# A change to a kernel

A Trainium2 kernel in raw Bass. Each change is traced through the code before it is run; then its result is given, and at the end why.

## The inputs

The reference program's inputs, by name, type and shape:

~~~text
L0_attn_a_hidden_states: float32 [16, 1024, 256]
L0_attn_a_Wq: float32 [256, 256]
L0_attn_a_Wk: float32 [256, 256]
L0_attn_a_Wv: float32 [256, 256]
L0_attn_a_Wb: float32 [256, 4]
L0_attn_a_conv_q_w: float32 [256, 4]
L0_attn_a_conv_k_w: float32 [256, 4]
L0_attn_a_conv_v_w: float32 [256, 4]
L0_attn_a_local_w: float32 [256, 7]
L0_attn_a_mid_w: float32 [256, 25]
L0_attn_a_r_w1: float32 [312, 624]
L0_attn_a_r_b1: float32 [624]
L0_attn_a_r_w2: float32 [624, 16]
L0_attn_a_r_b2: float32 [16]
L0_attn_a_mix_w: float32 [4, 64]
L0_attn_a_onorm_w: float32 [64]
L0_attn_a_Wo: float32 [256, 256]
L0_attn_b_w_qkv: float32 [768, 256]
L0_attn_b_w_out: float32 [256, 256]
L0_ffn_slot_init: float32 [64, 256]
L0_ffn_slot_scale: float32 [64, 1]
L0_ffn_w1: float32 [128, 512]
L0_ffn_b1: float32 [128]
L0_ffn_w2: float32 [64, 128]
L0_ffn_b2: float32 [64]
L0_ffn_gru_wih: float32 [768, 256]
L0_ffn_gru_whh: float32 [768, 256]
L0_ffn_gru_bih: float32 [768]
L0_ffn_gru_bhh: float32 [768]
L0_ffn_wv: float32 [256, 256]
L0_ffn_bv: float32 [256]
L0_ffn_wo: float32 [256, 256]
L0_ffn_bo: float32 [256]
L0_ffn_tau: float32 [1]
~~~

## The kernel

This version passes the check below. Parts that the changes do not touch are left out, as marked.

~~~python
from collections import namedtuple
from contextlib import ExitStack
import numpy as np
import concourse.bass as bass
from concourse import mybir
ALU = mybir.AluOpType
ACT = mybir.ActivationFunctionType
AX = mybir.AxisListType
F32 = mybir.dt.float32
BF16 = mybir.dt.bfloat16
P = 128
SEQS, L, D = 16, 1024, 256
T = L // P
HALVES = D // P
BANK = 512
NB = L // BANK
H, DH = 4, 64
MID, LOCAL = 25, 7
SHIFTS, CG = 4, 32
GROUPS = D // CG
MID_STEPS, LOCAL_STEPS = -(-MID // SHIFTS), -(-LOCAL // SHIFTS)
PAD = SHIFTS * (MID_STEPS - 1)
# ... lines 23 to 25 left out
HC = -(-HID // P)
HLAST = HID - (HC - 1) * P
FLOOR = 0.01
EPS = 1e-5
SLOTS, FH, TOPK = 64, 128, 8
# ... lines 31 to 34 left out
CHUNK = 32
BLOCKS = P // CHUNK
def chain_of(eng, sem):
    count = [0]
    def settle(ins):
        count[0] += 1
        ins.then_inc(sem, 1)
        eng.wait_ge(sem, count[0])
    return settle
def bc(ap, n):
    return ap.unsqueeze(len(ap.shape)).to_broadcast(list(ap.shape) + [n])
def named(kind, **things):
    return namedtuple(kind, things)(**things)
def by_blocks(ap, n):
    return ap[:].rearrange("p t (h n) -> p (t h) n", n=n)
def sems(nc, ctx, prefix, names, common=()):
    own = {n: ctx.enter_context(nc.semaphore(f"{prefix}_{n}")) for n in names.split()}
    return named("Semaphores", **own, **{n: x for n, x in zip(COMMON.split(), common)})
def clear(nc, s):
    nums = sorted(x.num for x in s)
    first = nums[0]
    for here, after in zip(nums, nums[1:] + [None]):
        if after != here + 1:
            nc.sync.sem_clear(range(first, here + 1))
            first = after
def setup(nc, w, k, ps, s, ones_rows):
    with ExitStack() as tmp:
        def sb(name, shape, dt=F32):
            return tmp.enter_context(nc.sbuf_tensor(name, shape, dt))
# ... lines 64 to 86 left out
        with nc.Block() as block:
            @block.sync
            def _(sp):
# ... lines 90 to 122 left out
                for dst, src in loads:
                    dst = dst if isinstance(dst, bass.AP) else dst[:]
                    sp.dma_start(dst, src, allow_slow_non_contiguous=True).then_inc(s.loaded, 16)
# ... lines 126 to 131 left out
            def _(pool):
                nc.gpsimd.memset(mean64[:], 1.0 / SLOTS).then_inc(s.const, 1)
                nc.gpsimd.memset(k.mhalf[:], -0.5).then_inc(s.const, 1)
                nc.gpsimd.memset(k.xn[:, :, D:D + 1], 1.0).then_inc(s.const, 1)
                pool.wait_ge(s.const, 2)
                pool.wait_ge(s.mix_square, 1)
                nc.gpsimd.tensor_tensor(mixv[:, 1, :], mixv[:, 0, :], k.mhalf[:, 0:HALVES], ALU.pow).then_inc(s.mix_square, 1)
                nc.gpsimd.memset(ones[:], 1.0).then_inc(s.const, 1)
# ... lines 140 to 210 left out
def norm_statistics(nc, k, s, settle, x, u):
    pair = slice(2 * u, 2 * u + 2)
    for t in (2 * u, 2 * u + 1):
        last = nc.vector.bn_stats(k.stats[:, t, :], x[:, t, :])
    settle(last)
    for t in (2 * u, 2 * u + 1):
        last = nc.vector.bn_aggr(k.mv[:, t, :], k.stats[:, t, :])
    settle(last)
    nc.vector.tensor_scalar(k.negm[:, pair], k.mv[:, pair, 0], -1.0, None, ALU.mult).then_inc(s.var, 1)
    nc.vector.tensor_scalar(k.vare[:, pair], k.mv[:, pair, 1], EPS, None, ALU.add).then_inc(s.var, 1)
def inverse_deviations(nc, k, s, pool):
    for u in range(T // 2):
        pair = slice(2 * u, 2 * u + 2)
        pool.wait_ge(s.var, 2 * (u + 1))
        nc.gpsimd.tensor_tensor(k.rstd[:, pair], k.vare[:, pair], k.mhalf[:, 0:2], ALU.pow).then_inc(s.rstd, 1)
        pool.wait_ge(s.rstd, 2 * u + 1)
        nc.gpsimd.tensor_tensor(k.shift[:, pair], k.rstd[:, pair], k.negm[:, pair], ALU.mult).then_inc(s.rstd, 1)
# ... lines 228 to 234 left out
def add_with_statistics(nc, k, s, dve, settle, out, base=None):
# ... lines 236 to 240 left out
def keep_warm(nc, k, scratch, n):
    for _ in range(n):
        nc.tensor.matmul(scratch, k.identb[:, 0:P], k.identb[:], start=True, stop=True)
# ... lines 244 to 250 left out
def turn_normed_act(nc, k, ps, s, act):
    for n in range(NB):
        act.wait_ge(s.xn_turned, HALVES * n + 1)
        nc.scalar.activation(k.xnT[:, 0, n * BANK:(n + 1) * BANK], ps[:, 4 + HALVES * n, :], ACT.Copy).then_inc(s.xn0, 1)
def turn_normed_dve(nc, k, ps, s, dve):
    for n in range(NB):
        dve.wait_ge(s.xn_turned, HALVES * n + 2)
        nc.vector.tensor_copy(k.xnT[:, 1, n * BANK:(n + 1) * BANK], ps[:, 4 + HALVES * n + 1, :]).then_inc(s.xn1, 1)
def first_norm(nc, k, ps, s, io):
    with nc.Block() as block:
        @block.scalar
        def _(act):
            for t in range(T):
                act.wait_ge(s.rstd, 2 * (t // 2 + 1))
                normalise_tile(nc, k, k.x0, t).then_inc(s.next_normed, 1)
            turn_normed_act(nc, k, ps, s, act)
        @block.vector
        def _(dve):
            settle = chain_of(dve, s.dve)
            dve.wait_ge(io.loaded, 16)
            for u in range(T // 2):
                norm_statistics(nc, k, s, settle, k.x0, u)
            turn_normed_dve(nc, k, ps, s, dve)
        @block.gpsimd
        def _(pool):
            inverse_deviations(nc, k, s, pool)
        @block.tensor
        def _(pe):
            pe.wait_ge(s.next_normed, T)
            turn_normed_pe(nc, k, ps, s)
    clear(nc, s)
def early_features(m):
    return m.prob[:].rearrange("p n c -> p (n c)").rearrange("p (t f h) -> p t f h", t=T, h=H)
def substitution_tensors(m):
# ... lines 285 to 292 stand in the diff
        rows, solved = slice(j + 1, CHUNK), slice(0, j + 1)
        shape = [P, CHUNK - 1 - j, j + 1]
        settle(nc.vector.tensor_tensor(product[:, rows, solved], X[:, j:j + 1, solved].to_broadcast(shape),
                                       block_a[:, rows, j:j + 1].to_broadcast(shape), ALU.mult))
        last = nc.vector.tensor_tensor(X[:, rows, solved], X[:, rows, solved], product[:, rows, solved], ALU.add)
# ... lines 298 to 313 stand in the diff
            nc.gpsimd.memset(pre[:, :, :, 0:3], 0.0).then_inc(s.padded, 1)
# ... lines 315 to 347 stand in the diff
                for u in range(T // 2):
                    if i == 1:
                        pe.wait_ge(s.tm, u + 1)
                    for j in range(2):
                        for a in range(HALVES):
# ... lines 353 to 366 stand in the diff
                        u = (i * HALVES + a) * NB + n
                        if u >= 4:
                            pe.wait_ge(s.pre, u - 3)
                        for c in range(HALVES):
# ... lines 371 to 407 stand in the diff
                        act.wait_ge(s.proj, u + 1)
                        if i == 2:
                            act.wait_ge(s.conv, a + 1)
                        nc.scalar.activation(pre[:, i % 2, a, 3 + n * BANK:3 + (n + 1) * BANK], ps[:, u % 4, :],
                                             ACT.Copy).then_inc(s.pre, 1)
# ... lines 413 to 461 stand in the diff
                        ins = nc.vector.scalar_tensor_tensor(acc[:, a, :], src[:, j:j + L], k.cw[:, tap, a, j:j + 1],
                                                             acc[:, a, :], ALU.mult, ALU.add)
                        if j < 3:
                            settle(ins)
# ... lines 466 to 594 stand in the diff
    C, HALF = CHUNK, 2 * CHUNK
    B0, B1, B2, B3 = (slice(C * b, C * (b + 1)) for b in range(BLOCKS))
    TOP, LOW = slice(0, HALF), slice(HALF, P)
    KSU, O, ST, KQ, AT_T, L5, L6 = 0, 1, 2, (3, 4), 5, 6, 7
    with ExitStack() as tmp:
        def sb(name, shape):
            return tmp.enter_context(nc.sbuf_tensor(name, shape, F32))
# ... lines 602 to 611 left out
        def bank(b, n, first=0):
# ... lines 613 to 621 left out
        steps = [[step - lag for lag in LAGS] for step in range(T + LAGS[-1])]
        with nc.Block() as block:
            @block.gpsimd
            def _(pool):
                nc.gpsimd.memset(AT5[:], 0.0).then_inc(s.zeroed, 1)
                nc.gpsimd.memset(Z[:], 0.0).then_inc(s.zeroed, 1)
                nc.gpsimd.memset(S[:], 0.0).then_inc(s.zeroed, 1)
                for t0, _, _, _, _, t in steps:
                    if t0 < T:
                        if t0 >= 2:
                            pool.wait_ge(s.summed, t0 - 1)
                        for n, (i, j) in enumerate(((0, 1), (0, 2), (1, 2))):
                            nc.gpsimd.tensor_tensor(squares[:, t0 % 2, 1 + n, :], paths[i][:, t0, :], paths[j][:, t0, :],
                                                    ALU.mult).then_inc(s.products, 1)
                    if t >= 0:
# ... lines 637 to 639 left out
                        for n in range(3):
                            nc.gpsimd.tensor_tensor(with_delta[:, t % 2, 1 + n, :], m.delta_tm[:, t, :], paths[n][:, t, :],
                                                    ALU.mult).then_inc(s.d_products, 1)
            @block.tensor
            def _(pe):
                for t0, t1, t2, t3, t4, t in steps:
                    if t == -1:
                        keep_warm(nc, k, ps[:, O, :], 10)
                    if t >= 0:
# ... lines 649 to 651 left out
                        for h in range(H):
                            rows = slice(DH * (h % 2), DH * (h % 2) + DH)
# ... lines 654 to 691 left out
                    if t >= 0:
                        pe.wait_ge(s.r, t + 1)
                        pe.wait_ge(s.t6, t + 1)
                        for h in range(H):
                            last = nc.tensor.matmul(ps[:, KSU, D + h * DH:D + (h + 1) * DH], TT[:, t, h * P:(h + 1) * P],
                                                    r[:, b, h * DH:(h + 1) * DH], start=False, stop=True,
                                                    skip_group_check=True)
# ... lines 699 to 711 left out
                    if t >= 0:
                        pe.wait_ge(s.u, t + 1)
                        if t < T - 1:
                            for a in range(HALVES):
                                last = nc.tensor.matmul(ps[:, ST, a * P:(a + 1) * P], m.k_tm[:, t, a * P:(a + 1) * P],
                                                        u[:, b, a * P:(a + 1) * P], start=(t == 0 and a == 0), stop=False,
                                                        skip_group_check=True)
                            last.then_inc(s.s_ps, 1)
                        pe.wait_ge(s.attn, 2 * (t + 1))
                        for h in range(H):
                            last = nc.tensor.matmul(ps[:, O, h * DH:(h + 1) * DH], attnT[:, b, h * P:(h + 1) * P],
                                                    u[:, b, h * DH:(h + 1) * DH], start=False, stop=True,
                                                    skip_group_check=True)
# ... lines 725 to 844 left out
def route(nc, k, m, ps, s):
    with ExitStack() as tmp:
        def sb(name, shape):
            return tmp.enter_context(nc.sbuf_tensor(name, shape, F32))
# ... lines 849 to 948 left out
def mix_and_project(nc, k, m, ps, s):
    with ExitStack() as tmp:
        def sb(name, shape):
            return tmp.enter_context(nc.sbuf_tensor(name, shape, F32))
# ... lines 953 to 960 left out
        SUMS = 6
# ... lines 962 to 967 left out
            def _(pool):
                for n in range(NB):
                    cols = slice(n * GN, (n + 1) * GN)
                    pool.wait_ge(s.scale_in, n + 1)
                    nc.gpsimd.tensor_tensor(scale[:, cols], ms[:, cols], k.mhalf[:, 0:GN], ALU.pow).then_inc(s.scale, 1)
                inverse_deviations(nc, k, s, pool)
# ... lines 974 to 992 left out
            def _(act):
                for n in range(NB):
                    for a in range(HALVES):
                        act.wait_ge(s.mixed, HALVES * n + a + 1)
                        nc.scalar.activation(sqT[:, a, half(n)], ps[:, HALVES * n + a, :], ACT.Square,
                                             scale=k.mixc[:, a:a + 1]).then_inc(s.square, 1)
                    for a in range(HALVES):
                        nc.scalar.activation(mT[:, a, half(n)], ps[:, HALVES * n + a, :], ACT.Copy).then_inc(s.kept, 1)
                for n in range(NB):
                    act.wait_ge(s.scale, n + 1)
                    nc.scalar.activation(of(wide, n), bc(scale[:, n * GN:(n + 1) * GN], DH), ACT.Copy).then_inc(s.wide, 1)
                normalise(nc, k, s, act, k.x1)
# ... lines 1005 to 1056 left out
def slot_ffn(nc, k, ps, s, tag, io=None, store=None, load=None):
    with ExitStack() as tmp:
        def sb(name, shape):
            return tmp.enter_context(nc.sbuf_tensor(name, shape, F32))
        hT = sb(f"{tag}_ht", [FH, L])
        lg = sb(f"{tag}_lg", [P, T, SLOTS])
        left = sb(f"{tag}_left", [P, T, SLOTS])
# ... lines 1064 to 1238 left out
            def _(pool):
                inverse_deviations(nc, k, s, pool)
            if store is not None:
                @block.sync
                def _(sp):
                    sp.dma_start(k.x0[:], load).then_inc(io.loaded, 16)
                    for n in range(NB):
                        half = slice(n * (T // NB), (n + 1) * (T // NB))
                        sp.wait_ge(s.x_out, (n + 1) * (T // 2 // NB))
                        sp.dma_start(store[:, half], k.x1[:, half]).then_inc(io.stored, 16)
# ... lines 1249 to 1253 left out
STEPS = [(n, kt) for n in range(NB) for kt in range((n + 1) * (BANK // P))]
NSTEPS = len(STEPS)
# ... lines 1256 to 1292 left out
def softmax_attention(nc, k, ps, s, stacked, ones_rows):
    with ExitStack() as tmp:
        def sb(name, shape, dt=F32):
            return tmp.enter_context(nc.sbuf_tensor(name, shape, dt))
# ... lines 1297 to 1497 left out
        with nc.Block() as block:
            @block.gpsimd
            def _(pool):
                settle = chain_of(pool, s.pool)
                nc.gpsimd.memset(va[:, :, :, AD:AD + 1], 1.0).then_inc(s.const, 1)
                for u in range(2 * HALVES * NB):
                    i, a, n = unit(u)
                    cols = slice(n * BANK, (n + 1) * BANK)
                    pool.wait_ge(s.second, u + 1)
                    nc.gpsimd.tensor_tensor(parts[i][:, 2, a, cols], rest[:, u, :], parts[i][:, 1, a, cols],
                                            ALU.subtract).then_inc(s.third, 1)
                for h in range(AG * NB):
                    split_max_pool(pool, settle, h)
                inverse_deviations(nc, k, s, pool)
            @block.tensor
            def _(pe):
# ... lines 1514 to 1531 left out
                for gs in range(AG * NSTEPS):
                    first, end = max_ops_before(gs), max_ops_before(gs + 1)
# ... lines 1534 to 1578 left out
            def _(act):
                def part(u, which):
# ... lines 1581 to 1604 left out
            def _(dve):
                settle = chain_of(dve, s.dve)
                turn_normed_dve(nc, k, ps, s, dve)
                for u in range(2 * HALVES * NB):
                    i, a, n = unit(u)
                    dve.wait_ge(s.first, u + 1)
# ... lines 1611 to 1638 left out
            def _(sp):
                def stack(g, which, cols, done):
                    a, low = g // 2, (g % 2) * GH * AD
                    sp.wait_ge((s.first, s.second, s.third)[which], done)
# ... lines 1643 to 1648 left out
                def rows(h):
                    g, n = h // NB, h % NB
                    sp.wait_ge(s.ring_out, turn_use(h) + 1)
                    sp.dma_start(qs[NCOMB * AD:QROWS, g % NBUF, :, n * BANK:(n + 1) * BANK],
                                 mrow[:, h % 2, :]).then_inc((s.m_rows0, s.m_rows1)[n], 16)
# ... lines 1654 to 1664 left out
                for which in range(3):
                    stack(2, which, whole, 8)
                rows(2)
                rows(3)
                sp.wait_ge(s.scores, NSTEPS * GH)
                for which in range(3):
                    stack(3, which, whole, 8)
                for h in range(4, AG * NB):
                    rows(h)
        clear(nc, stacked)
        clear(nc, s)
COMMON = "dve var rstd xn_turned xn0 xn1"
SET_OF = {"su": 0, "pc": 0, "lc": 1, "dr": 0, "ro": 1, "mi": 0, "ff": 1, "sa": 0}
# ... lines 1678 to 1685 stand in the diff
    "mi": "part mixed square kept summed scale_in scale wide spread ot out",
    "ff": "h_ps h logits shifted exp alpha gathered at_ps alphat gi git_ps git gates rz_in rz n_in n mem memt_ps memt "
          "values_ps values out x_out next_normed next_turned next_kept",
    "sa": "const ones first second third rest qk_ps v_ps v_out slot_ready slot_free merged split m_turned m_rows0 m_rows1 scores ring_out "
          "sums o_out osb_turned pool stacked_late out turned ot1",
}
def sequence(nc, k, ps, s, stacked, bounce, ones_rows, store, load):
    with ExitStack() as first:
        def sf(name, shape):
            return first.enter_context(nc.sbuf_tensor(name, shape, F32))
        paths = sf("paths", [P, PATHS, T, D])
        m = named(
            "DeltaTensors",
            kT=sf("kT", [P, HALVES, L]), qT=sf("qT", [P, HALVES, L]),
            paths=paths, local_tm=paths[:, 0], mid_tm=paths[:, 1], v_tm=paths[:, 2], delta_tm=paths[:, 3],
            feats=k.xn[:, :, 0:FEATS],
            k_tm=sf("k_tm", [P, T, D]), ev=k.x1,
            beta=sf("beta", [P, T * H]), ss=sf("ss", [P, 2, T * H]),
            rn=sf("rn", [P, 2, T * H]), negd=sf("negd", [P, T * H]), e=sf("e", [P, T * H]),
            prob=sf("prob", [P, T * H, PATHS]))
        with ExitStack() as inner:
            pre = inner.enter_context(nc.sbuf_tensor("pre", [P, 2, HALVES, 3 + L], F32))
# ... lines 1708 to 1715 stand in the diff
    slot_ffn(nc, k, ps, s["ff"], "ffa")
    softmax_attention(nc, k, ps, s["sa"], stacked, ones_rows)
    slot_ffn(nc, k, ps, s["ff"], "ffb", s["io"], store=store, load=load)
def build(nc, w, y):
    with ExitStack() as ctx:
        def sb(name, shape, dt=F32):
            return ctx.enter_context(nc.sbuf_tensor(name, shape, dt))
        ps = ctx.enter_context(nc.psum_tensor("ps", [P, 8, BANK], F32))
        k = named(
            "Constants",
            wq=sb("wq", [P, HALVES, D]), wk=sb("wk", [P, HALVES, D]), wv=sb("wv", [P, HALVES, D]),
            wb=sb("wb", [P, HALVES, H]), cw=sb("cw", [P, 3, HALVES, 4]),
            stack=sb("stack", [P, (MID_STEPS + LOCAL_STEPS) * GROUPS, CG]),
# ... lines 1729 to 1731 left out
            ident=sb("ident", [P, P]), identb=sb("identb", [P, 4 * P], BF16),
            incl=sb("incl", [P, P]),
            causal=sb("causal", [P, P], BF16), causalT=sb("causalT", [P, P], BF16), ones2=sb("ones2", [P, 2]),
            invtau=sb("invtau", [P, 1]), w1x=sb("w1x", [P, HALVES, FH]), w2T=sb("w2T", [FH, SLOTS]),
            b2=sb("b2", [P, SLOTS]), wihT=sb("wihT", [P, HALVES, 3 * D]), hs=sb("hs", [SLOTS, D]),
            hbias=sb("hbias", [FH, 1]), grz=sb("grz", [SLOTS, 2 * D]), hn=sb("hn", [SLOTS, D]),
            bihn=sb("bihn", [SLOTS, D]), wvo=sb("wvo", [P, HALVES, D]), bvo=sb("bvo", [SLOTS, D]),
            wqkvT=sb("wqkvT", [P, HALVES, 3 * D]), woutT=sb("woutT", [P, HALVES, D]),
            mhalf=sb("mhalf", [P, 2 * T * H]),
            x0=sb("x0", [P, T, D]), x1=sb("x1", [P, T, D]), xn=sb("xn", [P, T, D + 1]), xnT=sb("xnT", [P, HALVES, L]),
            stats=sb("stats", [P, T, 6]), mv=sb("mv", [P, T, 2]), vare=sb("vare", [P, T]), negm=sb("negm", [P, T]), shift=sb("shift", [P, T]), rstd=sb("rstd", [P, T]),
        )
        common = [sems(nc, ctx, f"common{i}", COMMON) for i in range(2)]
        ones_rows = nc.dram_tensor("ones_rows", [QROWS - NCOMB * AD, NBUF, GH, L], BF16, kind="Internal").ap()
        with ExitStack() as early:
            setup(nc, w, k, ps, sems(nc, early, "su", SETUP_SEMS, common[SET_OF["su"]]), ones_rows)
        s = {n: sems(nc, ctx, n, names, () if n == "io" else common[SET_OF[n]]) for n, names in SEMS.items()}
        stacked = [ctx.enter_context(nc.semaphore(f"sa_stacked{g}")) for g in range(AG)]
        next_x_view = w["x"].rearrange("b (t p) d -> b p t d", p=P)
        y_view = y.rearrange("b (t p) d -> b p t d", p=P)
        bounce = nc.dram_tensor("bounce", [3, BLOCKS, T * H, CHUNK, CHUNK], F32, kind="Internal").ap()
        with nc.Block() as block:
            @block.sync
            def _(sp):
                sp.dma_start(k.x0[:], next_x_view[SEQS - 1]).then_inc(s["io"].loaded, 16)
                sp.sem_inc(s["io"].stored, 16 * NB)
        first_norm(nc, k, ps, s["ff"], s["io"])
        with nc.Fori(0, SEQS) as b:
            sequence(nc, k, ps, s, stacked, bounce, ones_rows, y_view[b], next_x_view[b])
        with nc.Block() as block:
            @block.sync
            def _(sp):
                sp.wait_ge(s["io"].loaded, 16)
                sp.wait_ge(s["io"].stored, 16 * NB)
def laid_out(inputs):
    def a(name):
        return np.asarray(inputs[name])
    def lags(w, taps, steps):
        padded = np.zeros((D, SHIFTS * steps), w.dtype)
        padded[:, :taps] = w[:, ::-1]
        return padded.reshape(GROUPS, CG, steps, SHIFTS).transpose(3, 1, 2, 0).reshape(P, steps * GROUPS)
    def rows(v, n):
        return np.broadcast_to(v.reshape(1, -1), (n, v.size))
# ... lines 1775 to 1777 left out
    own, ffn = "L0_attn_a_", "L0_ffn_"
# ... lines 1779 to 1814 left out
~~~

## The check

Each version is built for the chip and then run in the instruction-level simulator with its race detector on. The run must end, and the outputs must be finite and agree with the reference within bounds. A version can fail by a data race, a semaphore race, a deadlock, NaN or inf, wrong values, a read of memory that it has not written, or a refusal by the build. The simulator fills memory that was never written with NaN and refuses most reads of bytes that still belong to an earlier tile.

## Change 1, to the kernel above

~~~diff
--- before.py
+++ after.py
@@ -285,8 +285,8 @@
     def two_squares(ap):
         flat = ap.rearrange("p t d -> p (t d)").rearrange("p (s i j) -> p s i j", i=CHUNK, j=CHUNK)
         return flat[:, 0], flat[:, 1]
-    return two_squares(m.delta_tm) + two_squares(m.local_tm)
-EARLY_COLUMNS = 6
+    block_a, (X, XT) = two_squares(m.delta_tm)[0], two_squares(m.local_tm)
+    return block_a, XT, X, XT
 def substitute(nc, dve, settle, m, columns):
     block_a, product, X, _ = substitution_tensors(m)
     for j in columns:
@@ -298,16 +298,25 @@
         if j < columns[-1]:
             settle(last)
     return last
-def project_and_convolve(nc, k, m, rep, pre, A, bounce, ps, s, io):
+def project_and_convolve(nc, k, m, rep, pre, A, TT, bounce, ps, s, lc, io):
     def channel_major(ap):
         return ap.rearrange("p t d -> p (t d)").rearrange("p (a l) -> p a l", a=HALVES)
-    vT, acc = channel_major(m.delta_tm), channel_major(m.ev[:])
+    vT = channel_major(m.delta_tm)
+    accs = [channel_major(m.k_tm[:]), channel_major(m.v_tm), channel_major(m.k_tm[:])]
     sq = [channel_major(m.local_tm), channel_major(m.mid_tm)]
     outs = [m.kT, vT, m.qT]
-    AB = 6
+    AB, SUMS = 6, 7
     TAPS = (1, 2, 0)
     GRAM = (4, 0, 2, 4)
     BETA, SS = slice(0, T * H), (slice(2 * T * H, 3 * T * H), slice(4 * T * H, 5 * T * H))
+    Xd = m.delta_tm
+    block_a, product, X, XT = substitution_tensors(m)
+    def out_cm(a, col, n):
+        r, c = 4 * a + col // D, col % D
+        return k.xn[:, r:r + n // D, 0:D] if n >= D else k.xn[:, r, c:c + n]
+    units = [(c, a, n) for c in range(2) for a in range(HALVES) for n in range(NB)]
+    def rows(b):
+        return slice(CHUNK * b, CHUNK * (b + 1))
     with nc.Block() as block:
         @block.gpsimd
         def _(pool):
@@ -315,33 +324,55 @@
             pool.wait_ge(s.padded, 1)
             nc.gpsimd.memset(rep[:, :, 0:PAD + SHIFTS - 1], 0.0).then_inc(s.padded, 1)
             X = substitution_tensors(m)[2]
-            pool.wait_ge(s.sums, 1)
+            pool.wait_ge(s.sums, HALVES)
             nc.gpsimd.memset(X, 0.0).then_inc(s.unit, 1)
             pool.wait_ge(s.unit, 1)
             nc.gpsimd.memset(X.rearrange("p i j -> p (i j)")[:, 0:CHUNK * CHUNK:CHUNK + 1], 1.0).then_inc(s.unit, 1)
+            pool.wait_ge(s.conv, 3 * HALVES)
+            nc.gpsimd.memset(TT, 0.0).then_inc(lc.zeroed, 1)
+            pool.wait_ge(s.ss, 2)
+            nc.gpsimd.tensor_tensor(m.rn[:], m.ss[:], k.mhalf[:].rearrange("p (i n) -> p i n", i=2),
+                                    ALU.pow).then_inc(lc.rnorm, 1)
+            pool.wait_ge(lc.inverse, 1)
+            nc.gpsimd.memset(Xd[:], 0.0).then_inc(lc.zeroed, 1)
         @block.sync
         def _(sp):
+            def copies(a):
+                sp.wait_ge(s.silu, HALVES + a + 1)
+                for sh in range(SHIFTS):
+                    for g in range(P // CG):
+                        sp.dma_start(rep[CG * sh:CG * (sh + 1), a * (P // CG) + g, PAD + sh:PAD + L],
+                                     vT[CG * g:CG * (g + 1), a, 0:L - sh]).then_inc((s.rep0, s.rep1)[a], 16)
             sp.wait_ge(s.padded, 2)
-            sp.wait_ge(s.silu, 2 * HALVES)
-            for sh in range(SHIFTS):
-                for g in range(P // CG):
-                    sp.dma_start(rep[CG * sh:CG * (sh + 1), g::P // CG, PAD + sh:PAD + L],
-                                 vT[CG * g:CG * (g + 1), :, 0:L - sh]).then_inc(s.rep, 16)
+            copies(0)
             sp.wait_ge(s.a, T)
             for b in range(BLOCKS):
                 part = slice(CHUNK * b, CHUNK * (b + 1))
                 sp.dma_start(bounce[0, b].rearrange("g r c -> r g c"),
                              by_blocks(A, P)[part, :, part]).then_inc(s.blocks_out, 16)
-            sp.wait_ge(s.rep, 16 * SHIFTS * (P // CG))
+            copies(1)
+            sp.wait_ge(s.rep0, 16 * SHIFTS * (P // CG))
             sp.wait_ge(s.blocks_out, 16 * BLOCKS)
             block_a = substitution_tensors(m)[0]
             sp.wait_ge(s.turned, T)
-            sp.dma_start(block_a, bounce[0].rearrange("b g r c -> (b g) r c")).then_inc(s.blocks, 16)
+            sp.dma_start(block_a, bounce[0].rearrange("b g r c -> (b g) r c")).then_inc(lc.blocks, 16)
+            sp.wait_ge(lc.inverse, 1)
+            sp.dma_start(bounce[1].rearrange("b g r c -> (b g) r c"), X).then_inc(lc.inverse_out, 16)
+            sp.wait_ge(lc.inverse, 2)
+            sp.dma_start(bounce[2].rearrange("b g r c -> (b g) r c"), XT).then_inc(lc.inverse_out, 16)
+            sp.wait_ge(lc.inverse_out, 32)
+            sp.wait_ge(lc.zeroed, 2)
+            for b in range(BLOCKS):
+                if b < 3:
+                    left = CHUNK * (b % 2)
+                    sp.dma_start(by_blocks(Xd, 2 * CHUNK)[rows(b), :, left:left + CHUNK],
+                                 bounce[1, b].rearrange("g r c -> r g c")).then_inc(lc.inverse_in, 16)
+                sp.dma_start(by_blocks(TT, P)[rows(b), :, rows(b)],
+                             bounce[2, b].rearrange("g r c -> r g c")).then_inc(lc.inverse_in, 16)
+            sp.wait_ge(lc.inverse_in, 16 * (2 * BLOCKS - 1))
         @block.tensor
         def _(pe):
             def to_token_major(i):
-                if i == 0:
-                    keep_warm(nc, k, ps[:, 7, :], 14)
                 pe.wait_ge(s.silu, HALVES * (i + 1))
                 if i == 0:
                     pe.wait_ge(s.a, 6)
@@ -353,14 +384,30 @@
                             last = nc.tensor.transpose(ps[:, u, j * D + a * P:j * D + (a + 1) * P],
                                                        outs[i][:, a, (2 * u + j) * P:(2 * u + j + 1) * P], k.ident[:])
                     last.then_inc(s.turned, 1)
-            def sums_of_squares(i):
-                for a in range(HALVES):
-                    pe.wait_ge(s.squared, HALVES * i + a + 1)
-                    for t in range(T):
-                        first = SS[i].start + t * H + 2 * a
-                        last = nc.tensor.matmul(ps[:, AB, first:first + 2], sq[i][:, a, t * P:(t + 1) * P], k.ones2[:],
-                                                start=False, stop=True, skip_group_check=True)
+            def sums_of_squares(i, a):
+                pe.wait_ge(s.squared, HALVES * i + a + 1)
+                for t in range(T):
+                    first = SS[i].start + t * H + 2 * a
+                    last = nc.tensor.matmul(ps[:, SUMS, first:first + 2], sq[i][:, a, t * P:(t + 1) * P], k.ones2[:],
+                                            start=(i == 0 and a == 0 and t == 0), stop=True, skip_group_check=True)
                 last.then_inc(s.sums, 1)
+            def betas(t):
+                for c in range(HALVES):
+                    last = nc.tensor.matmul(ps[:, AB, t * H:(t + 1) * H], k.xnT[:, c, t * P:(t + 1) * P],
+                                            k.wb[:, c, :], start=(t == 0 and c == 0), stop=(c == HALVES - 1),
+                                            skip_group_check=True)
+                if t == T - 1:
+                    last.then_inc(s.beta, 1)
+            def gram(u):
+                for j in range(2):
+                    t = 2 * u + j
+                    for h in range(H):
+                        part = slice(DH * (h % 2), DH * (h % 2) + DH)
+                        kt = m.kT[part, h // 2, t * P:(t + 1) * P]
+                        col = (2 * j + h // 2) * P
+                        last = nc.tensor.matmul(ps[:, GRAM[u] + h % 2, col:col + P], kt, kt,
+                                                start=(j == 0 and h < 2), stop=True, skip_group_check=True)
+                last.then_inc(s.gram, 1)
             for i, w in enumerate((k.wk, k.wv, k.wq)):
                 for a in range(HALVES):
                     for n in range(NB):
@@ -371,37 +418,59 @@
                             last = nc.tensor.matmul(ps[:, u % 4, :], w[:, c, a * P:(a + 1) * P],
                                                     k.xnT[:, c, n * BANK:(n + 1) * BANK],
                                                     start=(c == 0), stop=(c == HALVES - 1))
-                        last.then_inc(s.proj, 1)
-            for t in range(T):
-                for c in range(HALVES):
-                    last = nc.tensor.matmul(ps[:, AB, t * H:(t + 1) * H], k.xnT[:, c, t * P:(t + 1) * P],
-                                            k.wb[:, c, :], start=(t == 0 and c == 0), stop=(c == HALVES - 1),
-                                            skip_group_check=True)
-            last.then_inc(s.beta, 1)
+                            if c == HALVES - 1:
+                                last.then_inc(s.proj, 1)
+                            if i == 2:
+                                betas(HALVES * (u - 8) + c)
+            pe.wait_ge(s.silu, HALVES)
+            gram(0)
+            pe.wait_ge(s.pre, 3 * HALVES * NB)
+            gram(1)
+            sums_of_squares(0, 0)
+            gram(2)
+            sums_of_squares(0, 1)
             pe.wait_ge(s.tanh, 1)
-            sums_of_squares(0)
-            pe.wait_ge(s.pre, 3 * HALVES * NB)
-            for u in range(T // 2):
-                if u == 3:
-                    pe.wait_ge(s.a, 2)
-                for j in range(2):
-                    t = 2 * u + j
-                    for h in range(H):
-                        part = slice(DH * (h % 2), DH * (h % 2) + DH)
-                        kt = m.kT[part, h // 2, t * P:(t + 1) * P]
-                        col = (2 * j + h // 2) * P
-                        last = nc.tensor.matmul(ps[:, GRAM[u] + h % 2, col:col + P], kt, kt,
-                                                start=(j == 0 and h < 2), stop=True, skip_group_check=True)
-                last.then_inc(s.gram, 1)
+            keep_warm(nc, k, ps[:, AB, :], 6)
+            pe.wait_ge(s.a, 2)
+            gram(3)
+            pe.wait_ge(s.ss, 1)
+            for a in range(HALVES):
+                sums_of_squares(1, a)
             to_token_major(0)
-            keep_warm(nc, k, ps[:, 7, :], 4)
-            pe.wait_ge(s.ss, 1)
-            sums_of_squares(1)
             to_token_major(1)
-            keep_warm(nc, k, ps[:, 7, :], 14)
+            keep_warm(nc, k, ps[:, AB, :], 4)
+            pe.wait_ge(s.padded, 2)
+            pe.wait_ge(s.a, T)
+            pe.wait_ge(s.ss, 2)
+            for u, (c, a, n) in enumerate(units):
+                steps, base = ((MID_STEPS, 0), (LOCAL_STEPS, MID_STEPS))[c]
+                if u in (0, NB):
+                    pe.wait_ge((s.rep0, s.rep1)[a], 16 * SHIFTS * (P // CG))
+                if u >= 4:
+                    pe.wait_ge(lc.evac, u - 3)
+                for j in range(steps):
+                    for g in range(P // CG):
+                        gg = a * (P // CG) + g
+                        last = nc.tensor.matmul(
+                            ps[CG * g:CG * (g + 1), 4 + u % 4, :], k.stack[:, (base + j) * GROUPS + gg, :],
+                            rep[:, gg, PAD + n * BANK - SHIFTS * j:PAD + (n + 1) * BANK - SHIFTS * j],
+                            start=(j == 0), stop=(j == steps - 1))
+                last.then_inc(lc.conv, 1)
+                if u % 4 == 3:
+                    c = u // 4
+                    pe.wait_ge(lc.evac, u + 1)
+                    for v in range(T // 2):
+                        pe.wait_ge(*((lc.tm, v + 1) if c else (s.tm, T)))
+                        for j in range(2):
+                            for aa in range(HALVES):
+                                last = nc.tensor.transpose(
+                                    ps[:, v, j * D + aa * P:j * D + (aa + 1) * P],
+                                    out_cm(aa, (2 * v + j) * P, P), k.ident[:])
+                        last.then_inc(lc.turned, 1)
+            keep_warm(nc, k, ps[:, 4, :], 8)
         @block.scalar
         def _(act):
-            def evacuate(i, halves=range(HALVES)):
+            def evacuate(i, halves):
                 for a in halves:
                     for n in range(NB):
                         u = (i * HALVES + a) * NB + n
@@ -413,49 +482,65 @@
             def silu(i, halves=range(HALVES)):
                 for a in halves:
                     act.wait_ge(s.conv, HALVES * i + a + 1)
-                    nc.scalar.activation(outs[i][:, a, :], acc[:, a, :], ACT.Silu).then_inc(s.silu, 1)
-            def square(i):
-                act.wait_ge(s.silu, HALVES * (2 * i + 1))
-                for a in range(HALVES):
-                    nc.scalar.activation(sq[i][:, a, :], outs[2 * i][:, a, :], ACT.Square).then_inc(s.squared, 1)
+                    nc.scalar.activation(outs[i][:, a, :], accs[i][:, a, :], ACT.Silu).then_inc(s.silu, 1)
+            def square(i, a):
+                act.wait_ge(s.silu, HALVES * 2 * i + a + 1)
+                nc.scalar.activation(sq[i][:, a, :], outs[2 * i][:, a, :], ACT.Square).then_inc(s.squared, 1)
             def first_tap(i, a):
                 act.wait_ge(s.padded, 1)
-                if i == 0:
-                    act.wait_ge(io.stored, 16 * NB)
                 act.wait_ge(s.pre, (i * HALVES + a + 1) * NB)
-                if i:
-                    act.wait_ge(s.silu, HALVES * (i - 1) + a + 1)
-                nc.scalar.activation(acc[:, a, :], pre[:, i % 2, a, 0:L], ACT.Copy,
+                if i == 2:
+                    act.wait_ge(s.silu, a + 1)
+                nc.scalar.activation(accs[i][:, a, :], pre[:, i % 2, a, 0:L], ACT.Copy,
                                      scale=k.cw[:, TAPS[i], a, 0:1]).then_inc(s.tap, 1)
             def to_token_major(i, dst):
                 for u in range(T // 2):
                     act.wait_ge(s.turned, i * (T // 2) + u + 1)
                     nc.scalar.activation(dst[:, 2 * u:2 * u + 2, :].rearrange("p t d -> p (t d)"), ps[:, u, :],
                                          ACT.Copy).then_inc(s.tm, 1)
+            for i in range(2):
+                for a in range(HALVES):
+                    evacuate(i, (a,))
+                    first_tap(i, a)
+            silu(0)
             for a in range(HALVES):
-                evacuate(0, (a,))
-                first_tap(0, a)
-            evacuate(1)
-            for a in range(HALVES):
-                silu(0, (a,))
-                first_tap(1, a)
-            square(0)
-            evacuate(2)
+                evacuate(2, (a,))
+                first_tap(2, a)
+                silu(1, (a,))
+                square(0, a)
             act.wait_ge(s.beta, 1)
             nc.scalar.activation(m.beta[:], ps[:, AB, BETA], ACT.Tanh, scale=0.5).then_inc(s.tanh, 1)
             for a in range(HALVES):
-                silu(1, (a,))
-                first_tap(2, a)
-            silu(2)
+                silu(2, (a,))
+                square(1, a)
             to_token_major(0, m.k_tm[:])
-            square(1)
             to_token_major(1, m.v_tm)
+            act.wait_ge(s.tm, T)
+            act.wait_ge(s.sums, 2 * HALVES)
+            act.wait_ge(io.stored, 16 * NB)
+            nc.scalar.activation(m.ev[:], m.v_tm, ACT.Square).then_inc(lc.square, 1)
+            for c, dst in enumerate((m.mid_tm, m.local_tm)):
+                for u in range(4 * c, 4 * c + 4):
+                    a, n = units[u][1:]
+                    act.wait_ge(lc.conv, u + 1)
+                    nc.scalar.activation(out_cm(a, n * BANK, BANK), ps[:, 4 + u % 4, :].rearrange("p (r d) -> p r d", d=D),
+                                         ACT.Copy).then_inc(lc.evac, 1)
+                    if u == 4:
+                        act.wait_ge(lc.summed, 1)
+                        act.wait_ge(lc.tm, T // 2)
+                        nc.scalar.activation(m.ev[:], m.mid_tm, ACT.Square).then_inc(lc.square, 1)
+                if c:
+                    act.wait_ge(lc.inverse_out, 32)
+                for v in range(T // 2):
+                    act.wait_ge(lc.turned, c * (T // 2) + v + 1)
+                    nc.scalar.activation(dst[:, 2 * v:2 * v + 2, :].rearrange("p t d -> p (t d)"),
+                                         ps[:, v, :], ACT.Copy).then_inc(lc.tm, 1)
         @block.vector
         def _(dve):
             settle = chain_of(dve, s.dve)
-            def convolve(i, halves=range(HALVES)):
-                tap = TAPS[i]
-                for a in halves:
+            def convolve(i):
+                tap, acc = TAPS[i], accs[i]
+                for a in range(HALVES):
                     dve.wait_ge(s.tap, HALVES * i + a + 1)
                     src = pre[:, i % 2, a, :]
                     for j in range(1, 4):
@@ -466,129 +551,44 @@
                         else:
                             ins.then_inc(s.conv, 1)
             dve.wait_ge(s.padded, 1)
-            convolve(0)
-            convolve(1)
+            for i in range(3):
+                convolve(i)
             dve.wait_ge(s.tanh, 1)
             settle(nc.vector.tensor_scalar(m.beta[:], m.beta[:], 0.5, 0.5, ALU.mult, ALU.add))
-            dve.wait_ge(s.sums, 1)
-            nc.vector.tensor_scalar(m.ss[:, 0, :], ps[:, AB, SS[0]], 1e-12, None, ALU.add).then_inc(s.ss, 1)
+            dve.wait_ge(s.sums, HALVES)
+            nc.vector.tensor_scalar(m.ss[:, 0, :], ps[:, SUMS, SS[0]], 1e-12, None, ALU.add).then_inc(s.ss, 1)
             dve.wait_ge(s.ss, 1)
             settle(nc.vector.reciprocal(m.negd[:], m.ss[:, 0, :]))
             settle(nc.vector.tensor_tensor(m.negd[:], m.negd[:], m.beta[:], ALU.mult))
             settle(nc.vector.tensor_scalar(m.negd[:], m.negd[:], -1.0, None, ALU.mult))
-            for half in range(HALVES):
-                convolve(2, (half,))
-                for u in (2 * half, 2 * half + 1):
-                    dve.wait_ge(s.gram, u + 1)
-                    for odd in range(2):
-                        nc.vector.tensor_tensor(
-                            by_blocks(A, P)[:, 2 * u * H + odd:(2 * u + 2) * H:2],
-                            ps[:, GRAM[u] + odd, :].rearrange("p (g n) -> p g n", n=P),
-                            bc(m.negd[:, 2 * u * H + odd:(2 * u + 2) * H:2], P), ALU.mult).then_inc(s.a, 1)
-            dve.wait_ge(s.sums, 2)
-            nc.vector.tensor_scalar(m.ss[:, 1, :], ps[:, AB, SS[1]], 1e-12, None, ALU.add)
-            dve.wait_ge(s.blocks, 16)
+            for u in range(T // 2):
+                dve.wait_ge(s.gram, u + 1)
+                for odd in range(2):
+                    nc.vector.tensor_tensor(
+                        by_blocks(A, P)[:, 2 * u * H + odd:(2 * u + 2) * H:2],
+                        ps[:, GRAM[u] + odd, :].rearrange("p (g n) -> p g n", n=P),
+                        bc(m.negd[:, 2 * u * H + odd:(2 * u + 2) * H:2], P), ALU.mult).then_inc(s.a, 1)
+            dve.wait_ge(s.sums, 2 * HALVES)
+            nc.vector.tensor_scalar(m.ss[:, 1, :], ps[:, SUMS, SS[1]], 1e-12, None, ALU.add).then_inc(s.ss, 1)
             dve.wait_ge(s.unit, 2)
-            substitute(nc, dve, settle, m, range(EARLY_COLUMNS))
-    clear(nc, io)
-    clear(nc, s)
-def long_convolutions(nc, k, m, rep, TT, bounce, ps, s):
-    Xd = m.delta_tm
-    block_a, product, X, XT = substitution_tensors(m)
-    def out_cm(a, col, n):
-        r, c = 4 * a + col // D, col % D
-        return k.xn[:, r:r + n // D, 0:D] if n >= D else k.xn[:, r, c:c + n]
-    units = [(c, a, n) for c in range(2) for a in range(HALVES) for n in range(NB)]
-    def rows(b):
-        return slice(CHUNK * b, CHUNK * (b + 1))
-    with nc.Block() as block:
-        @block.gpsimd
-        def _(pool):
-            nc.gpsimd.memset(TT, 0.0).then_inc(s.zeroed, 1)
-            nc.gpsimd.tensor_tensor(m.rn[:], m.ss[:], k.mhalf[:].rearrange("p (i n) -> p i n", i=2),
-                                    ALU.pow).then_inc(s.rnorm, 1)
-            pool.wait_ge(s.inverse, 1)
-            nc.gpsimd.memset(Xd[:], 0.0).then_inc(s.zeroed, 1)
-        @block.sync
-        def _(sp):
-            sp.wait_ge(s.inverse, 1)
-            sp.dma_start(bounce[1].rearrange("b g r c -> (b g) r c"), X).then_inc(s.inverse_out, 16)
-            sp.wait_ge(s.inverse, 2)
-            sp.dma_start(bounce[2].rearrange("b g r c -> (b g) r c"), XT).then_inc(s.inverse_out, 16)
-            sp.wait_ge(s.inverse_out, 32)
-            sp.wait_ge(s.zeroed, 2)
-            for b in range(BLOCKS):
-                if b < 3:
-                    left = CHUNK * (b % 2)
-                    sp.dma_start(by_blocks(Xd, 2 * CHUNK)[rows(b), :, left:left + CHUNK],
-                                 bounce[1, b].rearrange("g r c -> r g c")).then_inc(s.inverse_in, 16)
-                sp.dma_start(by_blocks(TT, P)[rows(b), :, rows(b)],
-                             bounce[2, b].rearrange("g r c -> r g c")).then_inc(s.inverse_in, 16)
-            sp.wait_ge(s.inverse_in, 16 * (2 * BLOCKS - 1))
-        @block.tensor
-        def _(pe):
-            for u, (c, a, n) in enumerate(units):
-                steps, base = ((MID_STEPS, 0), (LOCAL_STEPS, MID_STEPS))[c]
-                if u >= 4:
-                    pe.wait_ge(s.evac, u - 3)
-                for j in range(steps):
-                    for g in range(P // CG):
-                        gg = a * (P // CG) + g
-                        last = nc.tensor.matmul(
-                            ps[CG * g:CG * (g + 1), u % 4, :], k.stack[:, (base + j) * GROUPS + gg, :],
-                            rep[:, gg, PAD + n * BANK - SHIFTS * j:PAD + (n + 1) * BANK - SHIFTS * j],
-                            start=(j == 0), stop=(j == steps - 1))
-                last.then_inc(s.conv, 1)
-                if u % 4 == 3:
-                    c = u // 4
-                    pe.wait_ge(s.evac, u + 1)
-                    for v in range(T // 2):
-                        if c:
-                            pe.wait_ge(s.tm, v + 1)
-                        for j in range(2):
-                            for aa in range(HALVES):
-                                last = nc.tensor.transpose(
-                                    ps[:, 4 + v, j * D + aa * P:j * D + (aa + 1) * P],
-                                    out_cm(aa, (2 * v + j) * P, P), k.ident[:])
-                        last.then_inc(s.turned, 1)
-            keep_warm(nc, k, ps[:, 0, :], 8)
-        @block.scalar
-        def _(act):
-            nc.scalar.activation(m.ev[:], m.v_tm, ACT.Square).then_inc(s.square, 1)
-            for c, dst in enumerate((m.mid_tm, m.local_tm)):
-                for u in range(4 * c, 4 * c + 4):
-                    a, n = units[u][1:]
-                    act.wait_ge(s.conv, u + 1)
-                    nc.scalar.activation(out_cm(a, n * BANK, BANK), ps[:, u % 4, :].rearrange("p (r d) -> p r d", d=D),
-                                         ACT.Copy).then_inc(s.evac, 1)
-                    if u == 4:
-                        act.wait_ge(s.summed, 1)
-                        act.wait_ge(s.tm, T // 2)
-                        nc.scalar.activation(m.ev[:], m.mid_tm, ACT.Square).then_inc(s.square, 1)
-                if c:
-                    act.wait_ge(s.inverse_out, 32)
-                for v in range(T // 2):
-                    act.wait_ge(s.turned, c * (T // 2) + v + 1)
-                    nc.scalar.activation(dst[:, 2 * v:2 * v + 2, :].rearrange("p t d -> p (t d)"),
-                                         ps[:, 4 + v, :], ACT.Copy).then_inc(s.tm, 1)
-        @block.vector
-        def _(dve):
-            settle = chain_of(dve, s.dve)
-            substitute(nc, dve, settle, m, range(EARLY_COLUMNS, CHUNK - 1)).then_inc(s.inverse, 1)
-            dve.wait_ge(s.inverse, 1)
-            nc.vector.tensor_copy(XT, X.rearrange("p i j -> p j i")).then_inc(s.inverse, 1)
+            dve.wait_ge(lc.blocks, 16)
+            substitute(nc, dve, settle, m, range(CHUNK - 1)).then_inc(lc.inverse, 1)
+            dve.wait_ge(lc.inverse, 1)
+            nc.vector.tensor_copy(XT, X.rearrange("p i j -> p j i")).then_inc(lc.inverse, 1)
             early = early_features(m)
             for i, path in enumerate((m.v_tm, m.mid_tm)):
-                dve.wait_ge(s.square, i + 1)
+                dve.wait_ge(lc.square, i + 1)
                 nc.vector.tensor_reduce(early[:, :, 3 - i, :], m.ev[:].rearrange("p t (h d) -> p t h d", h=H), AX.X, ALU.add)\
-                    .then_inc(s.summed, 1)
+                    .then_inc(lc.summed, 1)
                 nc.vector.tensor_reduce(early[:, :, 1 - i, :], path.rearrange("p t (h d) -> p t h d", h=H), AX.X, ALU.add)
-            dve.wait_ge(s.summed, 2)
-            dve.wait_ge(s.rnorm, 1)
+            dve.wait_ge(lc.summed, 2)
+            dve.wait_ge(lc.rnorm, 1)
             settle(nc.vector.tensor_tensor(m.e[:], m.rn[:, 0, :], m.beta[:], ALU.mult))
             nc.vector.tensor_tensor(m.ev[:].rearrange("p t (h d) -> p (t h) d", h=H),
                                     m.v_tm[:].rearrange("p t (h d) -> p (t h) d", h=H), bc(m.e[:], DH), ALU.mult)
+    clear(nc, io)
     clear(nc, s)
+    clear(nc, lc)
 LAGS = (0, 1, 1, 1, 1, 2)
 def delta_rule(nc, k, m, A, TT, ps, s):
     Xd = m.delta_tm[:].rearrange("p t (h n) -> p (t h) n", n=2 * CHUNK)
@@ -1678,8 +1678,8 @@
 SETUP_SEMS = "loaded all_in const prepared hs pe back kept mix_square"
 SEMS = {
     "io": "loaded stored",
-    "pc": "padded proj pre tap conv silu beta tanh turned tm squared sums ss gram a blocks_out blocks unit rep",
-    "lc": "square summed conv evac turned tm zeroed rnorm inverse inverse_out inverse_in",
+    "pc": "padded proj pre tap conv silu beta tanh turned tm squared sums ss gram a blocks_out unit rep0 rep1",
+    "lc": "blocks square summed conv evac turned tm zeroed rnorm inverse inverse_out inverse_in",
     "dr": "zeroed products square summed d_products d_square d_summed at_ps at5 at6 y5_ps z "
           "x_ps x10 t01 t23 y6_ps y6 t_ps t6 kq attn ks r u_ps u s_ps state o o_out",
     "ro": "feats ft_ps ft h1_ps h1 partial_ps partial logits shifted exp",
@@ -1708,8 +1708,7 @@
             TT = pre[:].rearrange("p i a l -> p (i a l)")[:, 0:T * H * P].rearrange("p (t n) -> p t n", t=T)
             A = inner.enter_context(nc.sbuf_tensor("A", [P, T, H * P], F32))
             with nc.sbuf_tensor("rep", [P, GROUPS, PAD + L], F32) as rep:
-                project_and_convolve(nc, k, m, rep, pre, A, bounce, ps, s["pc"], s["io"])
-                long_convolutions(nc, k, m, rep, TT, bounce, ps, s["lc"])
+                project_and_convolve(nc, k, m, rep, pre, A, TT, bounce, ps, s["pc"], s["lc"], s["io"])
             delta_rule(nc, k, m, A, TT, ps, s["dr"])
         route(nc, k, m, ps, s["ro"])
         mix_and_project(nc, k, m, ps, s["mi"])
~~~

### Trace

1. Hunks in order.
 - `substitution_tensors`: `product` becomes `XT` (second half of `local_tm`); `block_a` stays the first half of `delta_tm`.
 - Signature and aliases: `accs` are `k_tm`, `v_tm`, `k_tm`; `SUMS = 7`; `Xd = m.delta_tm`.
 - Pool: X memset behind `s.sums` 2, TT memset behind `s.conv` 6, pow behind `s.ss` 2, Xd memset behind `lc.inverse` 1.
 - SP: `copies(0)` and `copies(1)` with `rep0`/`rep1`, block bounce, inverse bounce.
 - PE: interleaved `betas`, `gram`, `sums_of_squares`, then long convolutions in banks 4..7 and transposes in banks 0..3.
 - ACT: new tap/silu/square order, then evacuation.
 - DVE: all three convolutions, A, full substitution, features.
 - Clears of `io`, `s`, `lc` at the end; `SEMS` lists; one call instead of two.

2. Substitution storage. Each square is 32*32 = 1024 elements, half of a 2048-element row. `product` overwrites `sq[0][:, 1]`. Its last reader is `sums_of_squares(0, 1)`, and DVE has passed `dve.wait_ge(s.sums, HALVES)`. X overwrites `sq[0][:, 0]`, guarded by the Pool's same wait. The final `tensor_copy(XT, ...)` follows `dve.wait_ge(lc.inverse, 1)`, after every settled product. Clean.

3. Accumulators. `first_tap(2, a)` rewrites `k_tm` half a after `act.wait_ge(s.silu, a + 1)`, so silu(0, a) has read it. `to_token_major(0)` writes `k_tm` after `s.turned` 1; PE reaches that only after `sums_of_squares(1, a)`, which needs squared 3 and 4, hence silu 5 and 6. `v_tm` is rewritten after turned 5, which needs silu 4. These orders go through semaphores. Since `ev` is no longer an accumulator, the store wait moves to just before the first Square into `m.ev`, by `act.wait_ge(io.stored, 16 * NB)`.

4. Does `pre` survive long enough? Evacuation for i = 2 waits for conv a + 1, so convolve(0, a) is over. TT shares these bytes (4096 of 4108 elements) and is zeroed after `s.conv` 6, which comes after every tap and convolution read.

5. PE in projection. u = 0..3 run freely, u = 4 waits pre 1, u = 11 waits pre 8. `betas(2*(u-8)+c)` gives t = 0..7, u = 11 and c = 1 giving 7, so `s.beta` is reached. Start at t = 0, c = 0 clears bank 6; later columns find clear bits and overwrite, then c = 1 adds. The open projection group is in another bank, so its bits stay.

6. Gram banks: gram(0) 4,5; gram(1) 0,1 after pre 12; gram(2) 2,3; gram(3) 4,5 after `s.a` 2. Token-major into 0..3 waits `s.a` 6. Sums in bank 7: only (0,0,0) has start, and columns 64.. and 128.. are disjoint. DVE reads columns 64..95, then PE writes 128.. only after `s.ss` 1. keep_warm in bank 6 follows `s.tanh` 1, so the only reader is done.

7. Long convolution. Banks 4..7 need gram(3) read (`s.a` 8) and the second sums read (`s.ss` 2); both are waited. u = 0 waits rep0, u = 2 (a = 1) waits rep1, u = 4 waits evac 1, u = 7 waits evac 4. Transposes for c = 0 wait `s.tm` 8; for c = 1, lc.tm v + 1. ACT overwrites `xn` at u = 4 after lc.turned 4. The last keep_warm in bank 4 comes after evac 8.

8. Deadlock question: ACT at u = 4 waits `lc.summed` 1. DVE gives it after substitution and `lc.square` 1, and ACT issued that Square before the loop. Substitution needs `lc.blocks`; SP needs rep0, blocks_out 64 and turned 8, all before any conv evacuation. No cycle. `inverse_out` 32 needs inverse 2, given before the reductions.

9. `delta_tm` in its three roles: vT, block_a, Xd. The block DMA writes the first half, vT[:, 0]. Readers: copies(0), closed by `sp.wait_ge(s.rep0, 16 * SHIFTS * (P // CG))` (256), and the transposes, closed by turned 8. The second half is untouched by that DMA, so rep1 need not be waited there.

10. Then `pool.wait_ge(lc.inverse, 1)` and `nc.gpsimd.memset(Xd[:], 0.0)` clear both halves. Who still reads the second half? `copies(1)` issues 16 DMAs from `vT[CG * g:CG * (g + 1), a, 0:L - sh]` with a = 1, each adding 16 to `s.rep1`. Is their completion behind `lc.inverse` 1? Following back: inverse 1 comes from DVE's last add; DVE waited `s.unit` 2, `lc.blocks` 16, sums, gram and ss; `lc.blocks` comes from a DMA that SP issued after waiting rep0, blocks_out 64 and turned 8. None of these is rep1. The only wait on rep1 is PE's at u = NB, and its results (`lc.conv`, `lc.evac`) reach neither Pool nor substitution. The removed code waited on a single `s.rep` covering both halves before the block DMA; that wait went.

11. Could queue order close it? copies(1) precedes the block DMA on SP. The Trainium skill, on DMA completion order, says completion is not FIFO per issuing engine and names the completion semaphore as the ordering an author has. It also says that within one queue of one SDMA engine a later completion implies earlier reads have finished. The 32-partition and 128-partition shapes probably both spread over all 16 engines, so on the chip the read may well be over, and 31 substitution columns add much time. By semaphores, though, the memset is unordered with 16 DMA reads of the same bytes. Whether the detector credits queue order is not shown.

12. Would Xd's later DMA writes be affected? They follow `lc.zeroed` 2 and inverse_out 32, not rep1 either: the same gap.

13. Remaining: `mid_tm` is written by ACT after `s.sums` 4; `local_tm` after inverse_out 32; `ev` is rewritten after summed 1 and, by DVE, summed 2. `m.ss` is whole at `s.ss` 2. SEMS own counts: pc 19 before and after, lc 11 to 12. Waits on `padded`, `unit` and `zeroed` each count one engine's increments.

14. Weighing: banks, counts and progress close. The one open place is the Xd memset against the copies(1) reads, present on every schedule as a missing semaphore edge and unlikely to change values. The forecast is a data race report, with the doubt that same-queue order may be credited.

Verdict before the run: it fails with a data race (chance of passing: 35 in 100).

### Result

The version failed with a semaphore race.

~~~text
SemaphoreRace: DVE (I-1763) increments semaphore 100:common0_dve from 0 to 1 but is not ordered after SP (I-1140), which cleared it: on hardware the increment may land before that and be discarded.
~~~

## Trying a fix

The message says that DVE's I-1763 raises `common0_dve` from 0 to 1 with no order after SP's I-1140, the clear of it. `clear(nc, s)` runs on SP after a phase's block, and the other engines can enter the next block meanwhile. The change puts both phases in one block, chains DVE on pc's `s.dve` (set 0), clears set 0 after it, and `delta_rule` likely counts on set 0 at once. The call that replaces two sets it off. `clear(nc, lc)` also clears set 1, so moving dr to 1 would race too. Seven phases now form a ring, which two sets cannot alternate. The merged phase uses only `dve`; a private one suffices, with no common set for pc or lc.

~~~diff
--- before.py
+++ after.py
@@ -1675,9 +1675,9 @@
         clear(nc, s)
 COMMON = "dve var rstd xn_turned xn0 xn1"
-SET_OF = {"su": 0, "pc": 0, "lc": 1, "dr": 0, "ro": 1, "mi": 0, "ff": 1, "sa": 0}
+SET_OF = {"su": 0, "dr": 0, "ro": 1, "mi": 0, "ff": 1, "sa": 0}
 SETUP_SEMS = "loaded all_in const prepared hs pe back kept mix_square"
 SEMS = {
     "io": "loaded stored",
-    "pc": "padded proj pre tap conv silu beta tanh turned tm squared sums ss gram a blocks_out unit rep0 rep1",
+    "pc": "dve padded proj pre tap conv silu beta tanh turned tm squared sums ss gram a blocks_out unit rep0 rep1",
     "lc": "blocks square summed conv evac turned tm zeroed rnorm inverse inverse_out inverse_in",
     "dr": "zeroed products square summed d_products d_square d_summed at_ps at5 at6 y5_ps z "
@@ -1745,5 +1745,5 @@
         with ExitStack() as early:
             setup(nc, w, k, ps, sems(nc, early, "su", SETUP_SEMS, common[SET_OF["su"]]), ones_rows)
-        s = {n: sems(nc, ctx, n, names, () if n == "io" else common[SET_OF[n]]) for n, names in SEMS.items()}
+        s = {n: sems(nc, ctx, n, names, common[SET_OF[n]] if n in SET_OF else ()) for n, names in SEMS.items()}
         stacked = [ctx.enter_context(nc.semaphore(f"sa_stacked{g}")) for g in range(AG)]
         next_x_view = w["x"].rearrange("b (t p) d -> b p t d", p=P)
~~~

The merged phase now clears no common set, so from the second trip on `delta_rule` finds set 0 as `sa` left it, with two blocks between. The remaining order dr 0, ro 1, mi 0, ff 1, sa 0, ff 1 alternates. One semaphore is added to a pool that starts near number 100 and is likely close to full at 256. The `Xd` memset without a wait on `rep1` may still be reported, though the run got past it. Passing is more likely than not. Chance of passing: 77 in 100.

The patched version passed the check.

The run confirms that a private `dve` for the merged phase, with `pc` and `lc` off the common sets, removes the reported race; it was not run on a chip. The patch cures the fault and keeps the whole change at the price of one more semaphore. The tie to `delta_rule` rests on left-out lines. How close the pool is to full stayed a guess, and the build accepted it. The code shows no other place to mend.

## Why change 1 failed

The deciding rule comes from the message: an increment must be ordered after the clear of its semaphore. `clear` covers every semaphore in the tuple, common ones included. Before the change the block of `long_convolutions` stood between the clear that ended `project_and_convolve` and the next use of that set.

A chip could be harmed: engines are unsynchronised, and by the message the increment may be discarded, after which a `settle` wait could hang.

The trace in hindsight. Step 1 listed "Clears of `io`, `s`, `lc` at the end", but no later step visited them. Step 13 counted only each phase's own names and never asked which common set the next phase uses.

Steps 10 to 12 and 14 made the missing `rep1` wait the finding. Step 14's "The one open place" was false: the clear was open, and the place it named is closed by queue order. The patched version still has no `rep1` wait before `nc.gpsimd.memset(Xd[:], 0.0)` and passed. Step 11 said "probably" where it could compute: slowest dims of 32 and 128 both give k = 16, so the waited-for block DMA follows the copies on all 16 engines of SP's row. The Trainium skill, on DMA completion order, says a later completion on one queue and engine guarantees that earlier reads are finished, which covers this write-after-read and the "same gap" of step 12. The simulator pass itself settles nothing about the chip.

Step 8's "all before any conv evacuation" is too strong for one of its three items. PE waits rep0 and issues the turned 8 transposes before its first long convolution, so those two do come first. Nothing orders blocks_out 64 before the first evacuations; it merely does not depend on them.

To carry over. When phases that rotate shared semaphore sets are merged or removed, write out the new phase order, around the loop too, and check that no phase uses a set which its immediate predecessor clears at its end, unless something else orders its increments after that clear.
